# A change to a kernel

A Trainium2 kernel in raw Bass. Each change is traced through the code before it is run; then its result is given, and at the end why.

## The inputs

From the reference program:

~~~python
kernel_name = 'mk_hybrid_d1_jaxref_r8_27d63e'
~~~

The reference program's inputs, by name, type and shape:

~~~text
L0_attn_a_x: float32 [1, 2048, 128]
L0_attn_a_qkv_w: float32 [384, 128]
L0_attn_a_qkv_b: float32 [384]
L0_attn_a_proj_w: float32 [128, 128]
L0_attn_a_proj_b: float32 [128]
L0_attn_b_w_qkv: float32 [384, 128]
L0_attn_b_w_proj: float32 [128, 128]
L0_attn_b_b_proj: float32 [128]
L0_ffn_W_r: float32 [128, 128]
L0_ffn_W_k: float32 [128, 128]
L0_ffn_W_v: float32 [128, 128]
L0_ffn_mu_r: float32 [128]
L0_ffn_mu_k: float32 [128]
~~~

## The kernel

This version passes the check below. Parts that the changes do not touch are left out, as marked.

~~~python
from contextlib import ExitStack
import concourse.bass as bass
from concourse import mybir
ALU = mybir.AluOpType
ACT = mybir.ActivationFunctionType
AX = mybir.AxisListType
F32 = mybir.dt.float32
BF16 = mybir.dt.bfloat16
P = 128
N = 2048
C = 128
H = 16
D = C // H
NT = N // P
CHUNKS = 4
TPC = NT // CHUNKS
# ... lines 17 to 24 stand in the diff
SL = 64
S_MAX = 32
# ... lines 27 to 50 stand in the diff
B_PAIR = 0
B_RING = 4
B_OUT = 7
B_XT = 2
B_K, B_Q, B_V = 4, 5, 6
B_HT, B_R, B_KV, B_CTX = 0, 1, 2, 3
W_COLS = {}
for _name, _n in (("qkv", 3 * C), ("qkv_b", 3 * C), ("proj", C), ("proj_b", C), ("lin_qkv", 3 * C), ("lin_proj", C),
                  ("lin_proj_b", C), ("r", C), ("k", C), ("v", C), ("mu", 2)):
    W_COLS[_name] = (sum(n for _, n in W_COLS.values()), _n)
# ... lines 61 to 80 stand in the diff
    with ctx:
        def sb(name, shape, dt):
            return ctx.enter_context(nc.sbuf_tensor(name, shape, dt))
        def sem(name):
            return ctx.enter_context(nc.semaphore(name))
        ps = ctx.enter_context(nc.psum_tensor("ps", [P, 8, 512], F32))
# ... lines 87 to 90 left out
        stats = sb("stats", [P, TPC, 6], F32)
        mv = sb("mv", [P, CHUNKS, TPC, 2], F32)
        ve = sb("ve", [P, TPC], F32)
        neghalf = sb("neghalf", [P, TPC], F32)
        negone = sb("negone", [P, 1], F32)
        rstd = sb("rstd", [P, CHUNKS, TPC], F32)
        shift = sb("shift", [P, CHUNKS, TPC], F32)
        xn = sb("xn", [P, 2, TPC, C], F32)
# ... lines 99 to 108 stand in the diff
        first_raw = sb("first_raw", [P, 3104 + 4 * 512], F32)
        first = first_raw[:, 0:(4 + CHUNKS + POOL_K) * 512].rearrange("p (a t c) -> p a t c", t=TPC, c=C)
        qn = qn_raw[:, :].bitcast(BF16).rearrange("p (t h s) -> p t h s", t=NT, h=H)
        kn = kn_raw[:, :].bitcast(BF16).rearrange("p (t h s) -> p t h s", t=NT, h=H)
        kn_rows = kn_raw[:, :].bitcast(BF16).rearrange("p (t s) -> p t s", t=NT)
        qn_rows = qn_raw[:, :].bitcast(BF16).rearrange("p (t s) -> p t s", t=NT)
        kraw, krot, ktmp, qtmp = (first[:, m] for m in range(4))
        qraw, kraw_pool = first[:, 4:4 + CHUNKS], first[:, 4 + CHUNKS:]
        probs = kn_raw[:, 0:PROBS * 512].rearrange("p (b n) -> p b n", b=PROBS)
        at = PROBS * 512
        ot = kn_raw[:, at:at + 2 * 512].rearrange("p (b n) -> p b n", b=2)
# ... lines 120 to 122 left out
        proj = first_raw[:, 4640:5152]
        def wcol(name, a=0, b=None):
            at, n = W_COLS[name]
            return w[:, at + a:at + (n if b is None else b)]
        ident = kc[:, K_IDENT:K_IDENT + P]
# ... lines 128 to 131 left out
        qt = qn_raw[:, N + 4:2 * N + 4]
# ... lines 133 to 140 left out
        kn3 = late[:, 0:1024].rearrange("p (b t c) -> p b t c", b=2, t=TPC)
        vn3 = late[:, 1024:1024 + 2 * TPC * 132].rearrange("p (b t c) -> p b t c", b=2, t=TPC)
# ... lines 143 to 158 left out
        ht_s = sem("ht_ready")
# ... lines 160 to 165 left out
        q_split = sem("q_split")
# ... lines 167 to 174 left out
        kt_used = sem("keys_stored")
# ... lines 176 to 181 left out
        ring_s = sem("ring_ready")
        ring_used = sem("ring_used")
        pv_s = sem("sums_step_done")
        ot_s = sem("sums_stored")
        attn_s = sem("attn_ready")
# ... lines 187 to 191 left out
        sg_s, kr_s = sem("gate_ready"), sem("relu_ready")
        ks_s = sem("square_ready")
        xf_s = sem("ffn_added")
        q3_s, kv3_s = sem("lin_q_ready"), sem("lin_kv_ready")
        q3a_s, kv3a_s = sem("lin_q_stored"), sem("lin_kv_stored")
# ... lines 197 to 200 left out
        lt_s = sem("lin_out_turned")
        lta_s = sem("lin_out_stored")
        lp_s = sem("lin_proj_ready")
# ... lines 204 to 218 stand in the diff
        def _(sp):
            xv = x_in.rearrange("(t p) c -> p t c", p=P)
            ov = out.rearrange("(t p) c -> p t c", p=P)
            sp.dma_start(x[:, 0:TPC, :], xv[:, 0:TPC, :]).then_inc(x_in_s[0], 16)
            sp.dma_start(kc[:, :], k_in).then_inc(k_s, 16)
            sp.dma_start(w[:, 0:W_FIRST], w_in[:, 0:W_FIRST]).then_inc(w1_s, 16)
            for i in range(1, CHUNKS):
# ... lines 226 to 234 stand in the diff
            for n in range(UNITS):
                sp.wait_ge(max_s, n + 1)
                if n >= 2:
# ... lines 238 to 244 stand in the diff
                sp.dma_start(ov[:, i * TPC:(i + 1) * TPC, :], x[:, i * TPC:(i + 1) * TPC, :]).then_inc(out_s, 16)
            sp.wait_ge(out_s, 16 * CHUNKS)
        @block.gpsimd
        def _(pool):
# ... lines 249 to 304 left out
            def stack_q(i):
                pool.wait_ge(qv_taken, 2 * i + 1)
                link(rotate(qraw[:, i], i, 0))
                split(qraw[:, i], qn[:, i * TPC:(i + 1) * TPC], (0, 8, S_C), (16, 24), S_C + 8).then_inc(q_split, 1)
# ... lines 309 to 324 left out
            for i in range(CHUNKS):
                pool.wait_ge(qv_taken, 2 * i + 2)
                for g in range(QUADS):
                    at = 16 * (g % 2)
                    v = vt[:, i * TPC:(i + 1) * TPC, HQ * g:HQ * g + HQ, at:at + D]
                    bias = wcol("qkv_b", 2 * C + 32 * g, 2 * C + 32 * g + 32).rearrange("p (h d) -> p h d", h=HQ)
# ... lines 331 to 339 stand in the diff
                                   ALU.subtract).then_inc(max_s, 1)
            for i in range(1, CHUNKS):
# ... lines 342 to 350 stand in the diff
            pool.tensor_tensor(x[:, :, :], x[:, :, :], pb, ALU.add).then_inc(xb_s, 1)
            def scale_sums(m):
                pool.wait_ge(ring_used, ring(("sums", m)))
                v = turned.rearrange("p (t h b s) -> p t h b s", t=TPC, h=HQ, b=2)
                minus = negone[:, :].unsqueeze(1).unsqueeze(1).broadcast_to([P, TPC, HQ, 2])
                link(pool.tensor_tensor(rsum[:, :, :, :], v[:, :, :, :, D], minus, ALU.pow))
                for b in range(2):
                    at = 32 * (2 * (m % 2) + b)
                    ins = pool.tensor_tensor(attn[:, :, at:at + 32].rearrange("p t (h d) -> p t h d", h=HQ),
# ... lines 360 to 377 stand in the diff
            pool.wait_ge(xn_s, 3 * CHUNKS)
            pb = wcol("lin_proj_b").unsqueeze(1).broadcast_to([P, NT, C])
            pool.tensor_tensor(x[:, :, :], x[:, :, :], pb, ALU.add).then_inc(xb_s, 1)
# ... lines 381 to 383 left out
        def _(act):
            def store_ht(q, dst, bank=B_OUT):
                act.wait_ge(xt_s, q + 1)
                act.activation(dst, ps[:, bank, :], ACT.Copy).then_inc(ht_s, 1)
# ... lines 388 to 400 left out
            def store_qv(i):
                act.wait_ge(qv_mm, 2 * i + 1)
                act.activation(qraw[:, i], ps[:, B_Q, :].rearrange("p (t c) -> p t c", t=TPC),
                               ACT.Copy).then_inc(qv_taken, 1)
                act.wait_ge(qv_mm, 2 * i + 2)
                act.wait_ge(zeros_s, 2)
                to = vt[:, i * TPC:(i + 1) * TPC, :, :].rearrange("p t (a b h) s -> p (t a) b h s", a=2, b=2)
# ... lines 408 to 411 left out
            def repeats(i):
# ... lines 413 to 415 left out
                for to, of in ((16, 0), (24, 8), (S_C + 8, 0)):
                    last = act.activation(k[:, :, :, to:to + D], k[:, :, :, of:of + D], ACT.Copy)
                last.then_inc(dups_s, 1)
            def keys_of(bank, g, i):
                src = ps[:, bank, :].bitcast(BF16).rearrange("p (a n) -> p a n", a=2)
                return act.activation(kb[:, 2 * g:2 * g + 2, i * CW:(i + 1) * CW], src, ACT.Copy)
            def first_keys(i):
                act.wait_ge(kt_s, i + 1)
# ... lines 424 to 430 stand in the diff
            act.memzero(vt[:, NT // 2:, :, :]).then_inc(zeros_s, 1)
            apply_norm(0)
            apply_norm(1)
# ... lines 434 to 453 left out
            def store_beside(key):
                what, n = key[:2]
                act.wait_ge(ring_s, ring(key))
                of = ps[:, bank(key), :]
                if what == "sums":
                    if n == 0:
                        act.wait_ge(q_split, CHUNKS)
                    ins = act.activation(turned, of, ACT.Copy)
                elif what == "att":
                    ins = act.activation(attT, of, ACT.Copy)
                else:
# ... lines 465 to 471 stand in the diff
                for h in range(HQ):
                    key = ("scores", n, kt, h)
                    act.wait_ge(ring_s, ring(key))
                    j = g * HQ + h
                    if h == 0 and g >= PROBS // HQ:
# ... lines 477 to 488 stand in the diff
                            late_ht(1 if job == "ht" else 2, i)
            def late_ht(norm, i):
                dst = ht0 if norm == 2 else ht1
                if (norm, i) == (1, 0):
                    act.wait_ge(stacks_s[(UNITS - 1) % 2], turned_by(UNITS - 1, 0))
                store_ht(NORMS.index((norm, i)), dst[:, 1 + i * CW:1 + (i + 1) * CW], B_OUT if norm == 3 else B_HT)
            def gate_r(i):
                act.wait_ge(r_s, i + 1)
                if i >= 2:
                    act.wait_ge(xf_s, i - 1)
                act.activation(sg[:, i % 2, :], ps[:, B_R, :], ACT.Tanh, scale=0.5).then_inc(sg_s, 1)
            for key in start_keys:
                if key == start_keys[EARLY]:
                    repeats(CHUNKS - 1)
                    first_keys(CHUNKS - 1)
                act.wait_ge(ring_s, ring(key))
                keys_of(bank(key), *key[1:]).then_inc(ring_used, 1)
# ... lines 506 to 513 stand in the diff
            def ffn(i):
                q = CHUNKS + i
                act.wait_ge(kk_s, q + 1)
# ... lines 517 to 523 left out
                act.wait_ge(xf_s, q - 1)
                act.activation(sg[:, i % 2, :], ps[:, 3 * (i % 2), :], ACT.Tanh, scale=0.5).then_inc(sg_s, 1)
            def store_att3(i):
                act.wait_ge(lt_s, i + 1)
                act.activation(att3[:, i % 2, :], ps[:, 4 + i % 2, :], ACT.Copy).then_inc(lta_s, 1)
# ... lines 529 to 547 left out
        def _(pe):
            pe.wait_ge(k_s, 16)
            pe.wait_ge(identb_s, 1)
            def turn_xn(q, bank=B_OUT, free=None):
# ... lines 552 to 555 left out
                for t in range(TPC):
                    last = pe.transpose(ps[:, bank, t * P:(t + 1) * P], xn[:, q % 2, t, :], ident)
                last.then_inc(xt_s, 1)
            def qkv(i, part):
                if part == 0:
                    pe.wait_ge(ht_s, i + 1)
                    if i == 0:
                        pe.wait_ge(w1_s, 16)
                bank, m, free, ready = ((B_K, 1, k_taken, k_mm), (B_Q, 0, qv_taken, qv_mm),
                                        (B_V, 2, qv_taken, qv_mm))[part]
                if i >= 1:
                    pe.wait_ge(free, i if part == 0 else 2 * i - 2 + part)
                for t in range(TPC):
                    tile = i * TPC + t
                    last = pe.matmul(ps[:, bank, t * C:(t + 1) * C], ht0[:, 1 + tile * P:1 + (tile + 1) * P],
                                     wcol("qkv", m * C, (m + 1) * C), start=True, stop=True)
                last.then_inc(ready, 1)
            def turn_keys(bank, g, i):
                dst = ps[:, bank, :].bitcast(BF16)
                for a in range(2):
                    for t in range(TPC):
                        src = kn_rows[:, i * TPC + t, 2 * SL * (2 * g + a):2 * SL * (2 * g + a + 1)]
                        at = a * CW + t * P
                        last = pe.transpose(dst[:, at:at + P], src, identb[:, :])
                return last
            def first_keys(i):
                pe.wait_ge(dups_s, i + 1)
                if i == 0:
                    pe.wait_ge(pads_s, 1)
                else:
                    pe.wait_ge(kt_used, i)
                turn_keys(B_OUT, 0, i).then_inc(kt_s, 1)
            def first_queries():
# ... lines 589 to 596 stand in the diff
                turn_xn(i, B_XT + i % 2, i - 1)
            for i in range(2):
                first_turn(i)
# ... lines 600 to 605 left out
            for part in range(3):
                qkv(2, part)
            def ring_free(key):
                if ring(key, 1 - SCORE_BANKS) > 0:
# ... lines 610 to 641 stand in the diff
                pe.wait_ge(ot_s, m + 1)
                ring_free(key)
                for t in range(TPC):
# ... lines 645 to 651 stand in the diff
                last.then_inc(ring_s, 1)
            def project(key):
                pe.wait_ge(ring_used, ring(("att", key[1])))
                ring_free(key)
                for t in range(TPC):
                    last = pe.matmul(ps[:, bank(key), t * P:(t + 1) * P], attT[:, t * P:(t + 1) * P],
                                     wcol("proj"), start=True, stop=True)
                last.then_inc(ring_s, 1)
            def do_beside(key):
                what, n = key[:2]
                if what == "sums":
                    turn_sums(n)
                elif what == "att":
                    turn_attn(key)
                else:
                    project(key)
# ... lines 668 to 679 stand in the diff
                if g >= LAG:
                    sums(g - LAG, 0)
                scores(n, kt, (0, 1))
                if ahead < UNITS * STEPS:
# ... lines 684 to 687 left out
                if ahead + 1 < UNITS * STEPS:
                    u = (ahead + 1) // STEPS
                    if (ahead + 1) % STEPS == 0:
                        pe.wait_ge(queries_s[u % 2], turned_by(u, 1))
# ... lines 692 to 699 stand in the diff
                    for m, (z, at, wt) in enumerate(groups):
                        last = pe.matmul(ps[:, bank, t * width:(t + 1) * width], z[:, at + t * P:at + (t + 1) * P],
                                         wt, start=(m == 0), stop=(m == len(groups) - 1))
                return last
            def products_rk(q, i, r_bank, k_bank):
                pe.wait_ge(mix_s, 2 * q + 1)
                pe.matmul(ps[:, k_bank, :], wcol("k"), xk[:, i % 2, :], start=True, stop=True).then_inc(kk_s, 1)
                pe.wait_ge(mix_s, 2 * q + 2)
                natural(r_bank, ((xr[:, i % 2, :], 0, wcol("r")),)).then_inc(r_s, 1)
            def late_job(job, i):
                if job == "ht":
                    if i == 0:
                        pe.wait_ge(pair_used, 2 * UNITS * STEPS)
                    elif i == CHUNKS - 1:
                        pe.wait_ge(q3a_s, 2)
                    turn_xn(NORMS.index((1, i)), B_HT)
                elif job == "rk":
                    if i >= 1:
                        pe.wait_ge(sg_s, i)
                        pe.wait_ge(xf_s, i)
                    if i == CHUNKS - 1:
                        pe.wait_ge(kv3a_s, 2)
                    products_rk(i, i, B_R, B_KV)
                elif job == "v":
                    pe.wait_ge(ks_s, i + 1)
                    natural(B_KV, ((ks[:, i % 2, :], 0, wcol("v")),)).then_inc(v_s, 1)
                elif job == "ht3":
# ... lines 727 to 749 stand in the diff
                        last = pe.matmul(ps[:, B_CTX, 0:C + 1], kn3[:, i % 2, t, :], vn3[:, i % 2, t, 0:C + 1],
                                         start=(i == 0 and t == 0), stop=(i == CHUNKS - 1 and t == TPC - 1))
                    last.then_inc(ctx_s, 1)
            items = iter(start_keys)
            def turn_next():
                key = next(items)
                ring_free(key)
# ... lines 757 to 780 stand in the diff
            pe.wait_ge(w2_s, 16)
            pe.wait_ge(ring_used, RING0)
            for n in range(UNITS):
                for kt in range(STEPS):
                    step(n, kt)
# ... lines 786 to 803 stand in the diff
                b = 3 * (i % 2)
                if i >= 2:
                    pe.wait_ge(sg_s, q - 1)
                    pe.wait_ge(ks_s, q - 1)
                products_rk(q, i, b, b + 1)
            def ffn_v(i):
                q = CHUNKS + i
                pe.wait_ge(ks_s, q + 1)
                pe.wait_ge(xf_s, q - 1)
                natural(2 + 3 * (i % 2), ((ks[:, i % 2, :], 0, wcol("v")),)).then_inc(v_s, 1)
            pe.wait_ge(ctxm_s, 1)
            def lin_out(i):
                if i >= 2:
                    pe.wait_ge(ln_s, i - 1)
                for t in range(TPC):
                    last = pe.matmul(ps[:, 2 * (i % 2) + t // 2, (t % 2) * 256:(t % 2) * 256 + C + H],
                                     qt[:, i * CW + t * P:i * CW + (t + 1) * P], ctxm, start=True, stop=True)
                last.then_inc(lo_s, 1)
            def lin_turn(i):
# ... lines 823 to 825 left out
                for t in range(TPC):
                    last = pe.transpose(ps[:, 4 + i % 2, t * P:(t + 1) * P], at3[:, i % 2, t, :], ident)
# ... lines 828 to 858 left out
        def _(dve):
# ... lines 860 to 943 left out
            stack_k(0)
            stack_first_q()
            for i in range(1, DVE_K):
# ... lines 947 to 953 stand in the diff
                                      ps[:, B_PAIR + 2 * pr:B_PAIR + 2 * pr + 2, :],
                                      AX.X, ALU.max).then_inc(pair_used, 1)
                if s == STEPS - 1:
                    put_max(n)
            def put_max(n):
                dve.wait_ge(pair_used, 2 * (n + 1) * STEPS)
                if n >= 2:
# ... lines 961 to 967 stand in the diff
                link(dve.reciprocal(rsum[:, :, :, :], v[:, :, :, :, D]))
                for b in range(2):
                    at = 32 * (2 * (m % 2) + b)
                    ins = dve.tensor_tensor(attn[:, :, at:at + 32].rearrange("p t (h d) -> p t h d", h=HQ),
                                            v[:, :, :, b, 0:D],
                                            rsum[:, :, :, b].unsqueeze(3).broadcast_to([P, TPC, HQ, D]), ALU.mult)
                ins.then_inc(attn_s, 1)
            def add_last_proj():
                dve.wait_ge(last_s, 2)
                dve.wait_ge(xb_s, 1)
                tiles = x[:, (CHUNKS - 1) * TPC:CHUNKS * TPC, :]
# ... lines 979 to 989 stand in the diff
                dve.wait_ge(stacks_s[(UNITS - 1) % 2], turned_by(UNITS - 1, 0))
                dve.memset(ht1[:, 0:1], 0.0)
                dve.memset(vn3[:, :, :, C:C + 1], 1.0).then_inc(late_s, 1)
                dve.wait_ge(late_s, 1)
            def mix(q, i):
                dve.wait_ge(ht_s, NORMS.index((1 if q < CHUNKS else 3, i)) + 1)
# ... lines 996 to 1001 left out
                dve.scalar_tensor_tensor(xk[:, i % 2, :], diff, wcol("mu", 1, 2), before_, ALU.mult,
                                         ALU.add).then_inc(mix_s, 1)
                dve.scalar_tensor_tensor(xr[:, i % 2, :], diff, wcol("mu", 0, 1), before_, ALU.mult,
                                         ALU.add).then_inc(mix_s, 1)
            def gate_add(q, i, bank):
                t = slice(i * TPC, (i + 1) * TPC)
                dve.wait_ge(sg_s, q + 1)
                dve.wait_ge(v_s, q + 1)
                late_link(dve.scalar_tensor_tensor(vs, sg[:, i % 2, :], 1.0, ps[:, bank, :], ALU.add, ALU.mult))
                dve.scalar_tensor_tensor(x[:, t, :], vs.rearrange("p (t c) -> p t c", t=TPC), 0.5, x[:, t, :],
                                         ALU.mult, ALU.add).then_inc(xf_s, 1)
                dve.wait_ge(xf_s, q + 1)
            def late_job(job, i):
                if job == "constants":
                    late_constants()
                elif job == "stats":
                    ln_stats(i, NORMS[i][1], late_link)
                elif job == "apply":
                    ln_apply(i, NORMS[i][1])
                elif job == "mix":
                    mix(i, i)
                elif job == "square":
                    dve.wait_ge(kk_s, i + 1)
                    if i >= 2:
                        dve.wait_ge(v_s, i - 1)
                    late_link(dve.tensor_scalar(kr, ps[:, B_KV, :], 0.0, None, ALU.max))
# ... lines 1028 to 1068 stand in the diff
            heads = block_mask.rearrange("p (h d) -> p h d", h=H)[:, :, 0]
            dve.tensor_scalar(ctxm[:, C:C + H], heads, ksum, None, ALU.mult).then_inc(ctxm_s, 1)
            def lin_scale(i):
                dve.wait_ge(lo_s, i + 1)
# ... lines 1073 to 1082 left out
            def lin_add(i):
# ... lines 1084 to 1087 left out
                dve.tensor_tensor(x[:, t, :], x[:, t, :], ps[:, 6, :].rearrange("p (t c) -> p t c", t=TPC),
                                  ALU.add).then_inc(lx_s, 1)
# ... lines 1090 to 1136 left out
~~~

## The check

Each version is built for the chip and then run in the instruction-level simulator with its race detector on. The run must end, and the outputs must be finite and agree with the reference within bounds. A version can fail by a data race, a semaphore race, a deadlock, NaN or inf, wrong values, a read of memory that it has not written, or a refusal by the build. The simulator fills memory that was never written with NaN and refuses most reads of bytes that still belong to an earlier tile.

## Change 1, to the kernel above

~~~diff
--- before.py
+++ after.py
@@ -17,8 +17,11 @@
 CW = N // CHUNKS
 QUADS = 4
 HQ = H // QUADS
-UNITS = CHUNKS * QUADS
-STEPS = NT
+QW = CW // 2
+UT = TPC // 2
+UNITS = CHUNKS * QUADS * 2
+STEPS = NT // 2
+TOTAL = UNITS * STEPS
 LN_EPS = 1e-5
 Z_EPS = 2.0 ** -23
 SCALE = float(D) ** -0.5
@@ -27,24 +30,21 @@
 S_C = 40
 SCORE_BANKS = 3
 PROBS = 12
-LEAD = STEPS + 4
+LEAD = STEPS + 3
 LAG = 2
 SUMS_STEP = 2
 STORE_SUMS_STEP = LAG - 1
-ATT_STEP = 8
-PROJ_STEP = 10
-LATE_PE = {-1: [("ht", 0)], 0: [("ht", 1)], 1: [("rk", 0)], 2: [("v", 0), ("ht", 2)], 3: [("rk", 1)], 4: [("v", 1)],
-           5: [("ht3", 0)], 6: [("rk", 2)], 7: [("v", 2)], 9: [("qkv3", 0)], 11: [("ht3", 1)], 12: [("ht3", 2)]}
-LATE_ACT = {-1: [("ht", 0)], 0: [("ht", 1)], 1: [("gate", 0)], 2: [("ht", 2)], 3: [("gate", 1)],
-            5: [("ht3", 0)], 6: [("gate", 2)], 11: [("ht3", 1)], 12: [("ht3", 2)]}
-LATE_DVE = {-3: [("stats", 4), ("apply", 4)], -2: [("stats", 5), ("apply", 5)],
-            -1: [("constants", 0), ("mix", 0), ("stats", 6)], 0: [("mix", 1), ("apply", 6)], 1: [("square", 0)],
-            2: [("add", 0), ("stats", 7)], 3: [("mix", 2), ("square", 1), ("apply", 7)], 4: [("add", 1), ("stats", 8)],
-            6: [("square", 2), ("apply", 8)], 7: [("add", 2), ("stats", 9)], 9: [("apply", 9), ("qkv3", 0)]}
-QKV3 = {i: "kvq" for i in range(CHUNKS)}
-QKV3[CHUNKS - 2] = "kqv"
+LATE_PE = {7: [("ht", 0)], 8: [("ht", 1)], 9: [("rk", 0)], 10: [("v", 0), ("ht", 2)], 11: [("rk", 1)], 12: [("v", 1)],
+           13: [("ht3", 0), ("rk", 2)], 14: [("v", 2)]}
+LATE_ACT = {7: [("ht", 0)], 8: [("ht", 1)], 9: [("gate", 0)], 10: [("ht", 2)], 11: [("gate", 1)],
+            13: [("ht3", 0), ("gate", 2)]}
+LATE_DVE = {5: [("stats", 4), ("apply", 4)], 6: [("stats", 5), ("apply", 5)],
+            7: [("constants", 0), ("mix", 0), ("stats", 6)], 8: [("mix", 1), ("apply", 6)], 9: [("square", 0)],
+            10: [("add", 0), ("stats", 7)], 11: [("mix", 2), ("square", 1), ("apply", 7)], 12: [("add", 1), ("stats", 8)],
+            13: [("square", 2), ("apply", 8)], 14: [("add", 2), ("stats", 9)], 15: [("apply", 9)]}
 NORMS = [(0, i) for i in range(CHUNKS)] + [(which, i) for which in (1, 2) for i in range(CHUNKS - 1)]
 NORMS += [(1, CHUNKS - 1), (2, CHUNKS - 1)] + [(3, i) for i in range(CHUNKS)]
+HT_FREE = ((2, 0), (2, 2), (1, 3), (2, 3))
 ACT_NORMS = (0, 3)
 POOL_K = 2
 DVE_K = CHUNKS - POOL_K
@@ -61,20 +61,26 @@
 W_TOTAL = sum(n for _, n in W_COLS.values())
 W_FIRST = 6 * C
 K_COS, K_SIN, K_IDENT, K_BLOCK, K_TOTAL = 0, 64, 128, 256, 384
-def beside(n, kt):
-    if kt == SUMS_STEP and n > 0 and n % 2 == 0:
-        return [("sums", n // 2 - 1)]
-    if kt == ATT_STEP and n % QUADS == 0 and n > 0:
-        return [("att", n)]
-    if kt == PROJ_STEP and n % QUADS == 0 and n > 0:
-        return [("proj", n)]
+def chunk_of(n):
+    return n // (2 * QUADS)
+def quad_of(n):
+    return 2 * (n // QUADS % 2) + n % 2
+def half_of(n):
+    return n // 2 % 2
+def first_tile(n):
+    return TPC * chunk_of(n) + UT * half_of(n)
+def beside(n, s):
+    if s == SUMS_STEP and n > 0 and n % QUADS == 0:
+        return [("sums", n // QUADS - 1)]
+    if n % (2 * QUADS) == 1 and n > 1 and s in (0, 2):
+        return [("att" if s == 0 else "proj", n // (2 * QUADS))]
     return []
-LAST_ITEM = ("att", UNITS)
+LAST_ITEM = ("att", CHUNKS)
 def ring_places():
     keys = []
     for n in range(UNITS):
-        for kt in range(STEPS):
-            keys += [("scores", n, kt, h) for h in range(HQ)] + beside(n, kt)
+        for s in range(STEPS):
+            keys += [("scores", n, s, h) for h in range(HQ)] + beside(n, s)
     return keys + [LAST_ITEM]
 def build(nc, x_in, w_in, k_in, out):
     ctx = ExitStack()
@@ -99,10 +105,10 @@
         ht0 = sb("ht0", [P, N + 1], F32)
         kb = sb("kb", [P, H // 2, N], BF16)
         vt = sb("vt", [P, NT, H, 32], F32)
-        qa = sb("qa", [P, 2, HQ // 2, CW], BF16)
-        qb = sb("qb", [P, 2, HQ // 2, CW], BF16)
-        mpart = sb("mpart", [P, 2, TPC, HQ, TPC], F32)
-        negm = sb("negm", [P, 2, TPC, HQ], F32)
+        qa = sb("qa", [P, 2, HQ // 2, QW], BF16)
+        qb = sb("qb", [P, 2, HQ // 2, QW], BF16)
+        mpart = sb("mpart", [P, 2, UT, HQ, CHUNKS], F32)
+        negm = sb("negm", [P, 2, UT, HQ], F32)
         rsum = sb("rsum", [P, TPC, HQ, 2], F32)
         qn_raw = sb("qn_raw", [P, NT * H * SL // 2], F32)
         kn_raw = sb("kn_raw", [P, NT * H * SL // 2], F32)
@@ -204,15 +210,15 @@
         lx_s = sem("lin_added")
         out_s = sem("out_written")
         block = ctx.enter_context(nc.Block())
-        start_keys = [("keys", g, i) for g in range(1, QUADS) for i in range(CHUNKS - 1)]
+        start_keys = [("keys", 1, i) for i in range(CHUNKS - 1)]
         EARLY = len(start_keys)
-        start_keys += [("keys", g, CHUNKS - 1) for g in range(1, QUADS)]
+        start_keys += [("keys", 1, CHUNKS - 1)] + [("keys", g, i) for g in range(2, QUADS) for i in range(CHUNKS)]
         RING0 = len(start_keys)
         place = {key: i for i, key in enumerate(start_keys + ring_places())}
         def ring(key, plus=1):
             return place[key] + plus
         def turned_by(n, first):
-            return 16 * TPC * sum(m % 2 == n % 2 for m in range(first, n + 1))
+            return 16 * UT * sum(m % 2 == n % 2 for m in range(first, n + 1))
         def bank(key):
             return B_RING + place[key] % SCORE_BANKS
         @block.sync
@@ -226,9 +232,9 @@
                 sp.dma_start(x[:, i * TPC:(i + 1) * TPC, :], xv[:, i * TPC:(i + 1) * TPC, :]).then_inc(x_in_s[i], 16)
             sp.dma_start(w[:, W_FIRST:], w_in[:, W_FIRST:]).then_inc(w2_s, 16)
             def turn_queries(dst, done, n):
-                g = n % QUADS
-                for t in range(TPC):
-                    rows = qn_rows[:, TPC * (n // QUADS) + t, SL * HQ * g:SL * HQ * (g + 1)]
+                g = quad_of(n)
+                for t in range(UT):
+                    rows = qn_rows[:, first_tile(n) + t, SL * HQ * g:SL * HQ * (g + 1)]
                     sp.dma_start_transpose(dst[:, n % 2, :, t * P:(t + 1) * P], rows).then_inc(done[n % 2], 16)
             sp.wait_ge(q_split, 1)
             turn_queries(qa, queries_s, 1)
@@ -238,7 +244,7 @@
                     sp.wait_ge(ring_used, ring(("scores", n - 2, STEPS - 1, HQ - 1)))
                 turn_queries(qb, stacks_s, n)
                 if n + 2 < UNITS:
-                    sp.wait_ge(q_split, (n + 2) // QUADS + 1)
+                    sp.wait_ge(q_split, chunk_of(n + 2) + 1)
                     turn_queries(qa, queries_s, n + 2)
             for i in range(CHUNKS):
                 sp.wait_ge(xf_s, CHUNKS + i + 1)
@@ -331,9 +337,9 @@
                     ins = pool.tensor_tensor(v, v, bias.unsqueeze(1).broadcast_to([P, TPC, HQ, D]), ALU.add)
                 ins.then_inc(values_s, 1)
             def put_max(n):
-                q = n % QUADS
+                q = quad_of(n)
                 pool.wait_ge(neg_s, n + 1)
-                tiles = slice(TPC * (n // QUADS), TPC * (n // QUADS) + TPC)
+                tiles = slice(first_tile(n), first_tile(n) + UT)
                 slot = qn[:, tiles, HQ * q:HQ * q + HQ, S_MAX]
                 link(pool.tensor_copy(slot, negm[:, n % 2]))
                 pool.tensor_tensor(qn[:, tiles, HQ * q:HQ * q + HQ, S_MAX + 1], negm[:, n % 2], slot,
@@ -342,9 +348,8 @@
                 pool.wait_ge(q_split, i)
                 if i == 1:
                     pool.wait_ge(split_s, CHUNKS)
+                put_max(i - 1)
                 stack_q(i)
-                if i == 1:
-                    put_max(0)
             pool.wait_ge(w2_s, 16)
             pool.wait_ge(xn_s, CHUNKS)
             pb = wcol("proj_b").unsqueeze(1).broadcast_to([P, NT, C])
@@ -360,18 +365,17 @@
                                              v[:, :, :, b, 0:D],
                                              rsum[:, :, :, b].unsqueeze(3).broadcast_to([P, TPC, HQ, D]), ALU.mult)
                 ins.then_inc(attn_s, 1)
-            def add_proj(n):
-                pool.wait_ge(ring_used, ring(("proj", n)))
+            def add_proj(i):
+                pool.wait_ge(ring_used, ring(("proj", i + 1)))
                 pool.wait_ge(xb_s, 1)
-                i = n // QUADS - 1
                 tiles = x[:, i * TPC:(i + 1) * TPC, :]
                 pool.tensor_tensor(tiles, tiles, proj.rearrange("p (t c) -> p t c", t=TPC), ALU.add).then_inc(x1_s, 1)
             for n in range(UNITS):
-                if n % 2 == 0 and n > 0:
-                    scale_sums(n // 2 - 1)
                 if n % QUADS == 0 and n > 0:
-                    add_proj(n)
-                if n + 1 < UNITS:
+                    scale_sums(n // QUADS - 1)
+                if n % (2 * QUADS) == 1 and n > 1:
+                    add_proj(n // (2 * QUADS) - 1)
+                if CHUNKS - 1 <= n + 1 < UNITS:
                     put_max(n + 1)
             for q in range(CHUNKS, 3 * CHUNKS):
                 root(q)
@@ -424,7 +428,7 @@
                 keys_of(B_OUT, 0, i).then_inc(kt_used, 1)
             def first_queries():
                 act.wait_ge(q0t_s, 1)
-                src = ps[:, B_PAIR, :].bitcast(BF16).rearrange("p (a n) -> p a n", a=2)
+                src = ps[:, B_PAIR, 0:QW].bitcast(BF16).rearrange("p (a n) -> p a n", a=2)
                 act.activation(qa[:, 0, :, :], src, ACT.Copy).then_inc(q0_s, 1)
             def first_ht(i):
                 store_ht(i, ht0[:, 1 + i * CW:1 + (i + 1) * CW], B_XT + i % 2)
@@ -465,7 +469,7 @@
                     ins = act.activation(proj, of, ACT.Copy)
                 ins.then_inc(ring_used, 1)
             def store_sums(m):
-                act.wait_ge(pv_s, (2 * m + 2) * STEPS)
+                act.wait_ge(pv_s, (QUADS * m + QUADS) * STEPS)
                 act.activation(ot[:, m % 2, :], ps[:, B_OUT, :], ACT.Copy).then_inc(ot_s, 1)
             def step(n, kt):
                 g = n * STEPS + kt
@@ -477,12 +481,12 @@
                         act.wait_ge(pv_s, g - PROBS // HQ + 1)
                     act.activation(probs[:, j % PROBS, :], ps[:, bank(key), :], ACT.Exp,
                                    scale=SCALE).then_inc(ring_used, 1)
-                    if h == 1 and kt == STORE_SUMS_STEP and n >= 1 and n % 2 == 0:
-                        store_sums(n // 2 - 1)
+                    if h == 1 and kt == STORE_SUMS_STEP and n >= 1 and n % QUADS == 0:
+                        store_sums(n // QUADS - 1)
                 for key in beside(n, kt):
                     store_beside(key)
-                if n >= UNITS - 2:
-                    for job, i in LATE_ACT.get((n - UNITS + 1) * STEPS + kt, ()):
+                if g >= TOTAL - NT:
+                    for job, i in LATE_ACT.get(g - TOTAL + NT, ()):
                         if job == "gate":
                             gate_r(i)
                         else:
@@ -506,8 +510,10 @@
             for n in range(UNITS):
                 for kt in range(STEPS):
                     step(n, kt)
-            store_sums(UNITS // 2 - 1)
+            store_sums(UNITS // QUADS - 1)
             store_beside(LAST_ITEM)
+            late_ht(2, 1)
+            late_ht(2, 2)
             late_ht(1, CHUNKS - 1)
             gate_r(CHUNKS - 1)
             late_ht(2, CHUNKS - 1)
@@ -589,8 +595,8 @@
                 pe.wait_ge(q_split, 1)
                 dst = ps[:, B_PAIR, :].bitcast(BF16)
                 for a in range(2):
-                    for t in range(TPC):
-                        at = a * CW + t * P
+                    for t in range(UT):
+                        at = a * QW + t * P
                         last = pe.transpose(dst[:, at:at + P], qn_rows[:, t, 2 * SL * a:2 * SL * (a + 1)], identb[:, :])
                 last.then_inc(q0t_s, 1)
             def first_turn(i):
@@ -610,32 +616,28 @@
                     pe.wait_ge(ring_used, ring(key, 1 - SCORE_BANKS))
             def max_scores(g, pr):
                 n, s = divmod(g, STEPS)
-                j, t = divmod(s, TPC)
+                j, t = divmod(s, UT)
                 if g > 0:
                     pe.wait_ge(pair_used, 2 * g - 1 + pr)
                 for odd in range(2):
                     rows = slice(SL * odd, SL * odd + SL)
                     last = pe.matmul(ps[:, B_PAIR + 2 * pr + odd, :], qa[rows, n % 2, pr, t * P:(t + 1) * P],
-                                     kb[rows, 2 * (n % QUADS) + pr, j * CW:(j + 1) * CW], start=True, stop=True)
+                                     kb[rows, 2 * quad_of(n) + pr, j * CW:(j + 1) * CW], start=True, stop=True)
                 last.then_inc(pair_s, 1)
             def sums(g, half):
-                n, kt = divmod(g, STEPS)
+                n, s = divmod(g, STEPS)
+                opens = n % 2 == 0 and s == 0 and half == 0
+                if opens and n >= QUADS and n % QUADS == 0:
+                    pe.wait_ge(ot_s, n // QUADS)
                 if half == 0:
-                    if kt == 0 and n >= 1 and n % 2 == 0:
-                        pe.wait_ge(ot_s, n // 2)
-                    pe.wait_ge(ring_used, ring(("scores", n, kt, HQ - 1)))
-                opens, closes = kt == 0 and n % 2 == 0, kt == STEPS - 1 and n % 2 == 1
-                if opens or closes:
-                    if half == 1:
-                        return
-                    cols = slice(0, CW)
-                else:
-                    cols = slice(half * (CW // 2), (half + 1) * (CW // 2))
+                    pe.wait_ge(ring_used, ring(("scores", n, s, HQ - 1)))
+                cols = slice(QW * half_of(n), QW * half_of(n) + QW)
                 for h in range(HQ):
                     j = g * HQ + h
-                    last = pe.matmul(ps[32 * h:32 * h + 32, B_OUT, cols], vt[:, kt, HQ * (n % QUADS) + h, :],
-                                     probs[:, j % PROBS, cols], start=opens, stop=closes)
-                if cols.stop == CW:
+                    last = pe.matmul(ps[32 * h:32 * h + 32, B_OUT, cols], vt[:, 2 * s + half, HQ * quad_of(n) + h, :],
+                                     probs[:, j % PROBS, half * QW:(half + 1) * QW], start=opens,
+                                     stop=(n % 2 == 1 and s == STEPS - 1 and half == 1))
+                if half == 1:
                     last.then_inc(pv_s, 1)
             def turn_sums(m):
                 key = ("sums", m)
@@ -645,7 +647,7 @@
                     last = pe.transpose(ps[:, bank(key), t * P:(t + 1) * P], ot[:, m % 2, t * P:(t + 1) * P], ident)
                 last.then_inc(ring_s, 1)
             def turn_attn(key):
-                pe.wait_ge(attn_s, key[1] // 2)
+                pe.wait_ge(attn_s, 2 * key[1])
                 ring_free(key)
                 for t in range(TPC):
                     last = pe.transpose(ps[:, bank(key), t * P:(t + 1) * P], attn[:, t, :], ident)
@@ -668,12 +670,18 @@
             def scores(n, kt, heads):
                 if kt == 0 and heads[0] == 0:
                     pe.wait_ge(stacks_s[n % 2], turned_by(n, 0))
-                for h in heads:
-                    key = ("scores", n, kt, h)
-                    ring_free(key)
-                    rows = slice(SL * (h % 2), SL * (h % 2) + SL)
-                    pe.matmul(ps[:, bank(key), :], kb[rows, 2 * (n % QUADS) + h // 2, kt * P:(kt + 1) * P],
-                              qb[rows, n % 2, h // 2, :], start=True, stop=True).then_inc(ring_s, 1)
+                for half in range(2):
+                    for h in heads:
+                        key = ("scores", n, kt, h)
+                        if half == 0:
+                            ring_free(key)
+                        rows = slice(SL * (h % 2), SL * (h % 2) + SL)
+                        tile = 2 * kt + half
+                        last = pe.matmul(ps[:, bank(key), half * QW:(half + 1) * QW],
+                                         kb[rows, 2 * quad_of(n) + h // 2, tile * P:(tile + 1) * P],
+                                         qb[rows, n % 2, h // 2, :], start=True, stop=True)
+                        if half == 1:
+                            last.then_inc(ring_s, 1)
             def step(n, kt):
                 g = n * STEPS + kt
                 ahead = g + LEAD
@@ -692,8 +700,8 @@
                     max_scores(ahead + 1, 0)
                 for key in beside(n, kt):
                     do_beside(key)
-                if n >= UNITS - 2:
-                    for job in LATE_PE.get((n - UNITS + 1) * STEPS + kt, ()):
+                if g >= TOTAL - NT:
+                    for job in LATE_PE.get(g - TOTAL + NT, ()):
                         late_job(*job)
             def natural(bank, groups, width=P):
                 for t in range(TPC):
@@ -727,23 +735,22 @@
                     if i >= 1:
                         pe.wait_ge(q3a_s, 3 if i == CHUNKS - 1 else 1)
                     turn_xn(NORMS.index((2, i)), B_HT)
-                elif job == "qkv3":
+                elif job in ("q3", "k3", "v3"):
                     ffns = CHUNKS if i >= CHUNKS - 2 else CHUNKS - 1
-                    pe.wait_ge(ht_s, NORMS.index(((2, 0), (2, 2), (1, 3), (2, 3))[i]) + 1)
+                    pe.wait_ge(ht_s, NORMS.index(HT_FREE[i] if job == "q3" else (2, i)) + 1)
                     at = 1 + i * CW
-                    for what in QKV3[i]:
-                        if what == "q":
-                            pe.matmul(ps[:, B_HT, :], wcol("lin_qkv", 0, C), ht0[:, at:at + CW], start=True,
-                                      stop=True).then_inc(q3_s, 1)
-                            continue
-                        if what == "k":
-                            if i >= 1:
-                                pe.wait_ge(kv3a_s, i)
-                            pe.wait_ge(sg_s, ffns)
-                        else:
-                            pe.wait_ge(xf_s, ffns)
-                        m, bank = (1, B_R) if what == "k" else (2, B_KV)
-                        natural(bank, ((ht0, at, wcol("lin_qkv", m * C, (m + 1) * C)),)).then_inc(kv3_s, 1)
+                    if job == "q3":
+                        pe.matmul(ps[:, B_HT, :], wcol("lin_qkv", 0, C), ht0[:, at:at + CW], start=True,
+                                  stop=True).then_inc(q3_s, 1)
+                        return
+                    if job == "k3":
+                        if i >= 1:
+                            pe.wait_ge(kv3a_s, i)
+                        pe.wait_ge(sg_s, ffns)
+                    else:
+                        pe.wait_ge(xf_s, ffns)
+                    m, to = (1, B_R) if job == "k3" else (2, B_KV)
+                    natural(to, ((ht0, at, wcol("lin_qkv", m * C, (m + 1) * C)),)).then_inc(kv3_s, 1)
                 else:
                     pe.wait_ge(kv3a_s, i + 1)
                     for t in range(TPC):
@@ -757,24 +764,34 @@
                 turn_keys(bank(key), *key[1:]).then_inc(ring_s, 1)
             pe.wait_ge(q0_s, 1)
             pe.wait_ge(ht_s, CHUNKS)
-            KEYS_AT = (0, 5, 11)
             for s in range(LEAD):
-                if s < STEPS and s % TPC == 0:
-                    pe.wait_ge(kt_used, s // TPC + 1)
+                if s < STEPS and s % UT == 0:
+                    pe.wait_ge(kt_used, s // UT + 1)
                 if s == STEPS:
                     pe.wait_ge(queries_s[1], turned_by(1, 1))
+                if s >= STEPS and s % UT == 0:
+                    pe.wait_ge(ring_used, ring(("keys", 1, (s - STEPS) // UT)))
                 for pr in range(2):
                     max_scores(s, pr)
-                if s in KEYS_AT:
-                    first_keys(1 + KEYS_AT.index(s))
-                if 1 <= s <= 3:
-                    qkv(3, s - 1)
-                if s == KEYS_AT[1]:
+                if s == 0:
+                    first_keys(1)
+                    qkv(3, 0)
+                elif s == 1:
+                    qkv(3, 1)
+                    qkv(3, 2)
+                elif s == 2:
+                    first_keys(2)
+                elif s == 3:
                     pe.wait_ge(k_taken, CHUNKS)
                     pe.wait_ge(qv_taken, 2 * CHUNKS)
-                if KEYS_AT[1] <= s < KEYS_AT[2] + RING0 - EARLY:
                     turn_next()
-                    if s < KEYS_AT[1] + EARLY - (KEYS_AT[2] - KEYS_AT[1]):
+                elif s <= 5:
+                    turn_next()
+                    if s == 5:
+                        first_keys(3)
+                else:
+                    turn_next()
+                    if s >= 7:
                         turn_next()
             max_scores(LEAD, 0)
             pe.wait_ge(values_s, CHUNKS)
@@ -786,18 +803,21 @@
             for g in range(UNITS * STEPS - LAG, UNITS * STEPS):
                 for half in range(2):
                     sums(g, half)
-            pe.wait_ge(ot_s, UNITS // 2)
+            pe.wait_ge(ot_s, UNITS // QUADS)
             for t in range(TPC):
-                last = pe.transpose(ps[:, B_OUT, t * P:(t + 1) * P], ot[:, (UNITS // 2 - 1) % 2, t * P:(t + 1) * P], ident)
+                last = pe.transpose(ps[:, B_OUT, t * P:(t + 1) * P], ot[:, (UNITS // QUADS - 1) % 2, t * P:(t + 1) * P], ident)
             last.then_inc(last_s, 1)
+            late_job("q3", 0)
             do_beside(LAST_ITEM)
+            late_job("k3", 0)
             pe.wait_ge(ring_used, ring(LAST_ITEM))
             for t in range(TPC):
                 last = pe.matmul(ps[:, B_OUT, t * P:(t + 1) * P], attT[:, t * P:(t + 1) * P], wcol("proj"),
                                  start=True, stop=True)
             last.then_inc(last_s, 1)
-            for job, i in (("qkv3", 1), ("ctx", 0), ("ht", 3), ("ctx", 1), ("rk", 3), ("v", 3), ("qkv3", 2),
-                           ("ht3", 3), ("ctx", 2), ("qkv3", 3), ("ctx", 3)):
+            for job, i in (("ht3", 1), ("v3", 0), ("ht3", 2), ("ctx", 0), ("q3", 1), ("k3", 1), ("v3", 1), ("ht", 3), ("ctx", 1),
+                           ("rk", 3), ("v", 3), ("k3", 2), ("q3", 2), ("v3", 2), ("ht3", 3), ("ctx", 2), ("k3", 3), ("v3", 3),
+                           ("q3", 3), ("ctx", 3)):
                 late_job(job, i)
             def ffn_rk(i):
                 q = CHUNKS + i
@@ -947,7 +967,7 @@
                 stack_k(i)
             def take_max(g):
                 n, s = divmod(g, STEPS)
-                j, t = divmod(s, TPC)
+                j, t = divmod(s, UT)
                 for pr in range(2):
                     dve.wait_ge(pair_s, 2 * g + pr + 1)
                     dve.tensor_reduce(mpart[:, n % 2, t, 2 * pr:2 * pr + 2, j],
@@ -961,7 +981,7 @@
                     dve.wait_ge(max_s, n - 1)
                 dve.tensor_reduce(negm[:, n % 2], mpart[:, n % 2], AX.X, ALU.max, negate=True).then_inc(neg_s, 1)
             def scale_last_sums():
-                m = UNITS // 2 - 1
+                m = UNITS // QUADS - 1
                 dve.wait_ge(last_s, 1)
                 dve.wait_ge(attn_s, m)
                 v = ps[:, B_OUT, :].rearrange("p (t h b s) -> p t h b s", t=TPC, h=HQ, b=2)
@@ -979,11 +999,11 @@
                 dve.tensor_tensor(tiles, tiles, ps[:, B_OUT, :].rearrange("p (t c) -> p t c", t=TPC),
                                   ALU.add).then_inc(x1_s, 1)
             def step(n, kt):
-                ahead = n * STEPS + kt + LEAD
-                if ahead < UNITS * STEPS:
-                    take_max(ahead)
-                if n >= UNITS - 2:
-                    for job, i in LATE_DVE.get((n - UNITS + 1) * STEPS + kt, ()):
+                g = n * STEPS + kt
+                if g + LEAD < TOTAL:
+                    take_max(g + LEAD)
+                if g >= TOTAL - NT:
+                    for job, i in LATE_DVE.get(g - TOTAL + NT, ()):
                         late_job(job, i)
             def late_constants():
                 dve.wait_ge(q_split, CHUNKS)
@@ -1028,41 +1048,44 @@
                     dve.tensor_tensor(ks[:, i % 2, :], kr, kr, ALU.mult).then_inc(ks_s, 1)
                 elif job == "add":
                     gate_add(i, i, B_KV)
-                else:
+                elif job == "q3":
+                    dve.wait_ge(q3_s, i + 1)
+                    dve.tensor_scalar(qt[:, i * CW:(i + 1) * CW], ps[:, B_HT, :], 0.0, None, ALU.max).then_inc(q3a_s, 1)
+                elif job == "k3":
                     if i >= 2:
                         dve.wait_ge(ctx_s, i - 1)
-                    for what in QKV3[i]:
-                        if what == "q":
-                            dve.wait_ge(q3_s, i + 1)
-                            dve.tensor_scalar(qt[:, i * CW:(i + 1) * CW], ps[:, B_HT, :], 0.0, None,
-                                              ALU.max).then_inc(q3a_s, 1)
-                        elif what == "k":
-                            dve.wait_ge(kv3_s, 2 * i + 1)
-                            dve.tensor_scalar(kn3[:, i % 2, :, :], ps[:, B_R, :].rearrange("p (t c) -> p t c", t=TPC),
-                                              0.0, None, ALU.max)
-                        else:
-                            dve.wait_ge(kv3_s, 2 * i + 2)
-                            dve.tensor_copy(vn3[:, i % 2, :, 0:C],
-                                            ps[:, B_KV, :].rearrange("p (t c) -> p t c", t=TPC)).then_inc(kv3a_s, 1)
+                    dve.wait_ge(kv3_s, 2 * i + 1)
+                    dve.tensor_scalar(kn3[:, i % 2, :, :], ps[:, B_R, :].rearrange("p (t c) -> p t c", t=TPC),
+                                      0.0, None, ALU.max)
+                else:
+                    dve.wait_ge(kv3_s, 2 * i + 2)
+                    dve.tensor_copy(vn3[:, i % 2, :, 0:C],
+                                    ps[:, B_KV, :].rearrange("p (t c) -> p t c", t=TPC)).then_inc(kv3a_s, 1)
             for g in range(LEAD):
                 take_max(g)
             for n in range(UNITS):
                 for kt in range(STEPS):
                     step(n, kt)
             scale_last_sums()
+            late_job("q3", 0)
+            late_job("k3", 0)
             add_last_proj()
             dve.wait_ge(x1_s, CHUNKS)
             q = NORMS.index((1, CHUNKS - 1))
             ln_stats(q, CHUNKS - 1, late_link)
-            late_job("qkv3", 1)
+            for job in ("v3", 0), ("q3", 1), ("k3", 1):
+                late_job(*job)
             ln_apply(q, CHUNKS - 1)
+            late_job("v3", 1)
             for job in ("mix", "square", "add"):
                 late_job(job, CHUNKS - 1)
             q = NORMS.index((2, CHUNKS - 1))
             ln_stats(q, CHUNKS - 1, late_link)
-            late_job("qkv3", 2)
+            for job in "k3", "q3", "v3":
+                late_job(job, 2)
             ln_apply(q, CHUNKS - 1)
-            late_job("qkv3", CHUNKS - 1)
+            for job in "k3", "v3", "q3":
+                late_job(job, CHUNKS - 1)
             dve.wait_ge(ctx_s, CHUNKS)
             dve.tensor_tensor(ctxm[:, 0:C], block_mask, ps[:, B_CTX, 0:C], ALU.mult)
             late_link(dve.tensor_copy(ksum, ps[:, B_CTX, C:C + 1]))
~~~

### Trace

1. Hunks in order.
 - Constants: `QW` 256, `UT` 2, `UNITS` 32, `STEPS` 8, `TOTAL` 256, `LEAD` 11; new LATE tables and `HT_FREE`.
 - `chunk_of`, `quad_of`, `half_of`, `first_tile`, `beside` and `LAST_ITEM` change unit numbering and ring order.
 - `qa`, `qb`, `mpart` and `negm` shrink.
 - `start_keys` and `turned_by` change, with SP `turn_queries`.
 - Pool: `put_max`, the early q loop, `add_proj`, the main loop.
 - ACT: `first_queries`, `store_sums`, the late dispatch, two added `late_ht` calls.
 - PE: `first_queries`, `max_scores`, `sums`, `turn_attn`, `scores`, the late jobs q3/k3/v3, the pre-loop, the tail.
 - DVE: `take_max`, the last scale, the late dispatch, the split jobs, the tail.

2. Unit map. n=0..3 give (quad, half) = (0,0), (1,0), (0,1), (1,1); n=4..7 give quads 2,3; n=8 opens chunk 1. `first_tile(31)` = 12+2 = 14, so tiles 14 and 15. Every chunk/quad/half occurs once.

3. Shapes. The DMA rows are [128, 256] and the destination is `dst[:, n % 2, :, t*P:(t+1)*P]`, [128, 2, 128], t<2. PE's first queries fill 2·256 bf16 columns, which are 256 fp32 columns; ACT reads `ps[:, B_PAIR, 0:QW]` as 2×256 bf16. `mpart[.., t, 2pr:2pr+2, j]` has t<2 and j<4, and `negm` is [P, 2, 4]. These match `slot`, over two tiles and four heads.

4. Does the accumulation in B_OUT lose a half? `opens` holds at n=0, s=0, half 0, for each h (one 32-partition quadrant), columns 0:256. n=1 adds to the same columns with start False and stops at s=7, half 1. n=2 starts columns 256:512. The Trainium skill's PSUM page says such a start clears the bank's bits in that quadrant but not its data. Columns 0:256 get no further matmul before evacuation, so they survive. At n=4, `opens` waits `ot_s` 1, set after ACT's `pv_s` 32. `pv_s` rises once per g, at half 1.

5. Probabilities. `scores` puts key tile 2kt+half at `half*QW`; `sums` pairs `vt[:, 2*s+half]` with those columns. `ring_free` runs at half 0 and `ring_s` rises at half 1, h0 before h1. Heads 0 and 1 use different row tiles, but also different ring banks, so the row-tile bank conflict does not arise. ACT reuses a probs slot at g after `pv_s` g-2, and three steps of four slots are held. Good.

6. Pre-loop of PE. `start_keys` is (1,0),(1,1),(1,2),(1,3),(2,*),(3,*): EARLY 3, RING0 12. `turn_next` runs once each at s=3,4,5,6 and twice at s=7..10, 12 in all. Three precede `first_keys(3)` at s=5, as ACT does before `start_keys[EARLY]`. Waits on `kt_used`: s=0→1, 2→2, 4→3, 6→4; the transposes for 2, 3 and 4 were issued at s=0, 2 and 5. Relative order stays keys 1, qkv(3), keys 2. ACT lines 434 to 453, which meet those, are left out.
 Unit 1 needs keys of quad 1: s=8 waits key (1,0), s=10 key (1,1); `max_scores(11,0)` has j=1, covered. `queries_s[1]` is awaited at 32, which equals two DMAs. Later keys are covered by RING0.

7. Could Pool deadlock with `put_max(i-1)` ahead of `stack_q(i)`? `put_max(0)` needs g=7, in the pre-loop, which needs only `q_split` 1 and the four key chunks, and Pool has already waited `split_s` 4. `put_max(1)` needs g=15, taken at main step 4. `put_max(2)` needs g=23, at step 12; unit 2's queries come from chunk 0, so no `stack_q(3)` is needed. `stack_q(3)` then gives `q_split` 4, first awaited in the printed ACT code at unit 4, step 2. The main loop resumes with `put_max(3)` at n=2, so none is skipped or repeated.

8. Query buffers. SP writes qa for n+2 after `max_s` n+1, when unit n's maxima are over. It writes qb for n after scores(n-2,7,3). qa(n+2) is first read at step (n,4). At n=8 Pool waits sums 1, stored at (8,2), then does `put_max(9)`; at n=9 it waits proj 1, stored at (9,2), then does `put_max(10)`. Both come before their unit's scores, so no cycle forms. Do slot writes meet a DMA read? Adjacent units differ in quad or tile, and unit n's own qa read precedes its maximum.

9. Reuse of `turned`, `proj`, `attn`. `turned` is rewritten by ACT at n+4 without a direct wait. `scale_sums(m)` precedes `put_max(n+1)` on Pool, which reaches ACT through `max_s`, SP's DMA, PE and `ring_s`. `proj` is likewise safe before n=17. `turn_attn` waits 2·key: 2 at n=9, 8 at the end, from seven Pool increments plus DVE's. Columns 32·(2(m%2)+b) equal 32·quad.

10. Late tables. Index 7 is g=247. Take_max(255) is at DVE g=244, before index 5 needs Pool's roots. `late_constants` awaits unit 31's DMA, whose maximum is already done and whose SP wait is unit 29. DVE and PE interlock: square 0 at 9, v 0 at 10, add 0 at 10, rk 1 at 11, v 1 and add 1 at 12, ht3 0 and rk 2 at 13, v 2 and add 2 at 14. ACT stores q=7 and gates 2 at 13. No wait points to a later trip of its producer.

11. Tail, bank 0: q3 0 (`ht_s` 8), ht3 1 (`q3a_s` 1), ht3 2, q3 1 (`ht_s` 10), ht 3 (`q3a_s` 2), q3 2 (`ht_s` 11), ht3 3 (`q3a_s` 3), q3 3 (`ht_s` 12). Whether ht3 2 waits for ACT's store of q=8 lies in lines 552 to 555, left out. ACT stores q = 8, 9, 10, 11 in PE's order.
 Banks 1 and 2: k3 0 waits `sg_s` 3, v3 0 `xf_s` 3, k3 1 `kv3a_s` 1, rk 3 `kv3a_s` 2, k3 2 `sg_s` 4, k3 3 `kv3a_s` 3. `kv3_s` order is k0,v0,k1,v1,k2,v2,k3,v3, matching 2i+1 and 2i+2.

12. DVE tail against PE: scale, q3 0, k3 0, add proj, stats, v3 0, q3 1, k3 1, apply, v3 1. PE's ctx 0 waits v3 0, which waits only for the last projection, issued earlier. Apply of q=10 needs q=8 turned, issued before v3 0. For chunk 2 DVE takes k, q, v; for chunk 3 k, v, q; PE's orders agree. kn3 and vn3 reuse is guarded by `ctx_s` 1 and 2 at k3, before each v3. No cycle.

13. Weighing. No printed line yields a fault. The riskiest new access is the second-half start in B_OUT, closed by `opens` together with the stop at n odd, s=7, half 1. Next is the moved `stack_q`, closed by `act.wait_ge(q_split, CHUNKS)`. Residual risk lies in the left-out ACT start order and `turn_xn` waits. The forecast is a pass.

Verdict before the run: it passes the check (chance of passing: 84 in 100).

### Result

The version passed the check. It also gave the right result on a Trainium2 chip.

## Why change 1 passed

A near version failed with a data race:

~~~text
PsumBankConflict: PSUM bank conflict (core 0): PE WRITE(ps) and the earlier Activation READ(ps) both use PSUM bank 7, partitions 0-31, and nothing orders them: the earlier instruction is Activation instruction #135 and engine PE is only synchronized with Activation instructions through #133.
Prior Instruction I-988 : ACT Activation wait:S[sums_step_done]>=16 out=[dt.float32@kn_raw_set+6144:[[8192, 128], [1, 256]]] in=[dt.float32@ps_set+3584:[[4096, 128], [1, 256]], 0, 1, 0] func=ActivationFunctionType.Copy  update:S[sums_stored]++1
[cut]
~~~

From that version to this one (the hunks that bear on the fault; 3 others are left out):

~~~diff
--- before.py
+++ after.py
@@ -469,8 +469,7 @@
                     ins = act.activation(proj, of, ACT.Copy)
                 ins.then_inc(ring_used, 1)
-            def store_sums(two):
-                act.wait_ge(pv_s, (2 * two + 2) * STEPS)
-                cols = slice(QW * (two % 2), QW * (two % 2) + QW)
-                act.activation(ot[:, two // 2 % 2, cols], ps[:, B_OUT, cols], ACT.Copy).then_inc(ot_s, 1)
+            def store_sums(m):
+                act.wait_ge(pv_s, (QUADS * m + QUADS) * STEPS)
+                act.activation(ot[:, m % 2, :], ps[:, B_OUT, :], ACT.Copy).then_inc(ot_s, 1)
             def step(n, kt):
                 g = n * STEPS + kt
@@ -483,6 +482,6 @@
                     act.activation(probs[:, j % PROBS, :], ps[:, bank(key), :], ACT.Exp,
                                    scale=SCALE).then_inc(ring_used, 1)
-                    if h == 1 and kt == STORE_SUMS_STEP and n >= 1 and n % 2 == 0:
-                        store_sums(n // 2 - 1)
+                    if h == 1 and kt == STORE_SUMS_STEP and n >= 1 and n % QUADS == 0:
+                        store_sums(n // QUADS - 1)
                 for key in beside(n, kt):
                     store_beside(key)
@@ -629,6 +628,6 @@
                 n, s = divmod(g, STEPS)
                 opens = n % 2 == 0 and s == 0 and half == 0
-                if opens and n >= 4:
-                    pe.wait_ge(ot_s, n // 2 - 1)
+                if opens and n >= QUADS and n % QUADS == 0:
+                    pe.wait_ge(ot_s, n // QUADS)
                 if half == 0:
                     pe.wait_ge(ring_used, ring(("scores", n, s, HQ - 1)))
~~~

The easiest place to break was bank 7, `B_OUT`, where four units now share one accumulator tile. Units 0 and 1 sum into columns 0:256; unit 2 opens columns 256:512.

The near version stored each half alone. Its ACT read waited `sums_step_done` >= 16 and took 256 columns at ps+3584, which is `store_sums(0)` on columns 0:256, reached in unit 2. PE's opening wait there existed only for `n >= 4`, so unit 2's first matmuls wrote bank 7 with nothing ordering them against that read. The message does not print the PE instruction; a unit 2 sum is likely. Disjoint columns do not help: the PSUM page makes bank and quadrant the unit of collision, and the message names bank 7, partitions 0-31.

Here `act.wait_ge(pv_s, (QUADS * m + QUADS) * STEPS)` makes the first store wait for 32, after all of units 0 to 3. `n % QUADS == 0` places it in unit 4. `if opens and n >= QUADS and n % QUADS == 0:` with `pe.wait_ge(ot_s, n // QUADS)` holds unit 4's first write until that store has finished. No store falls in the middle of a group. The start at unit 2 clears bits, not data (PSUM page), so columns 0:256 survive until the read.

The trace in hindsight. The forecast was right. Step 4 decided it: `pv_s` 32 before the store and `ot_s` 1 before unit 4.

Step 7 is false in "which needs only `q_split` 1 and the four key chunks": before g=7, PE's pre-loop also waits `ht_s` 4, and at s=3 `k_taken` 4 and `qv_taken` 8. The pass shows no deadlock from them.

Step 12 is false in "which waits only for the last projection": `v3` 0 on DVE directly waits `kv3_s` 2, which PE's own `v3` 0 raises before `ctx` 0. The conclusion stands.

Step 13 is incomplete in "closed by `opens` together with the stop": the stop orders nothing and has no observable effect on hardware (PSUM page). The `pv_s` and `ot_s` waits order it against ACT's read.

Steps 6 and 11 left ACT's start order and the `turn_xn` waits open, being in left-out lines. The pass settles both for the simulator; the chip's right result is evidence for the chip, not proof for every schedule.

To carry over. When an accumulator bank is split into column halves filled at different times, check every read of one half against the matmuls writing the other by bank and quadrant, including an opening for which the write's wait is skipped.
